# A change to a kernel

A Trainium2 kernel in raw Bass. Each change is traced through the code before it is run; then its result is given, and at the end why.

## The kernel

This version passes the check below. Parts that the changes do not touch are left out, as marked.

~~~python
from contextlib import ExitStack
from dataclasses import dataclass
import math
import concourse.bass as bass
from concourse import mybir
F32 = mybir.dt.float32
F32R = mybir.dt.float32r
I32 = mybir.dt.int32
ALU = mybir.AluOpType
# ... lines 10 to 16 stand in the diff
EXP_LO = 1.670170079024566e-05
class Shapes:
    def __init__(self, x, ctx, cos, Wq, routed_up):
        self.B, self.N, self.D = x.shape
        self.S = ctx.shape[1]
        self.HD = 2 * cos.shape[1]
        self.INNER = Wq.shape[1]
        self.PAIRS = self.INNER // P
        self.KD = self.D // P
        self.QT = self.N // P
        self.KT = self.S // P
        self.E = routed_up.shape[0]
        self.F = routed_up.shape[2]
        self.U = self.N // 2
# ... lines 31 to 37 stand in the diff
    HS = sh.S // 2
    with ExitStack() as es:
        def sb(name, shape, dt=F32):
            return es.enter_context(nc.sbuf_tensor(name, shape, dt))
        def ps(name, shape, dt=F32):
            return es.enter_context(nc.psum_tensor(name, shape, dt))
        def sem(name):
            return es.enter_context(nc.semaphore(name))
        ident, tabs, wo, ones, gb = (keep[n] for n in ("ident", "tabs", "wo", "ones", "gb"))
        w_all, wv, ctx_all, lats = (keep[n] for n in ("w_all", "wv", "ctx_all", "lats"))
# ... lines 48 to 56 left out
        xn = sb("xn0", [P, QT, D])
# ... lines 58 to 64 left out
        s_cc, s_const = sem("s_cc"), sem("s_const")
# ... lines 66 to 101 left out
        def _(pool):
            pool.memset(ident[:], 0.0).then_inc(s_cc, 1)
            pool.memset(neg_half[:], -0.5)
# ... lines 105 to 113 stand in the diff
                pool.wait_ge(s_xvar, i + 1)
                pool.tensor_tensor(xr[:], xve[:], neg_half[:, 0:QT], ALU.pow).then_inc(s_xrstd, 1)
        @block.vector
        def _(v):
            def moments(src, st, m, var, tiles, s_stat, s_var, at):
# ... lines 119 to 121 left out
                v.wait_ge(s_stat, 2 * at + 1)
# ... lines 123 to 126 left out
                v.wait_ge(s_stat, 2 * at + 2)
                v.tensor_tensor(var[:], m[:, :, 1], var[:], ALU.add).then_inc(s_var, 1)
# ... lines 129 to 185 left out
        def _(act):
# ... lines 187 to 210 left out
                scale_shift(xfull[:, k], lats[:, 0, k], tp[4 + k], 2, k).then_inc(s_xfull, 1)
# ... lines 212 to 218 stand in the diff
    def ps(name, shape, dt=F32):
        return es.enter_context(nc.psum_tensor(name, shape, dt))
    def sem(name):
        return es.enter_context(nc.semaphore(name))
    ident, tabs, wo, ones, logits, gb = (keep[n] for n in ("ident", "tabs", "wo", "ones", "logits", "gb"))
    w_all, wv, ctx_all, lats = (keep[n] for n in ("w_all", "wv", "ctx_all", "lats"))
    cosT, sinT = tabs[:, 0], tabs[:, 1]
    w, ctxs = [w_all[:, i] for i in range(2)], [ctx_all[:, h] for h in range(2)]
    LAST = B - 1
    STEPS = KT
    PROBS = 4
# ... lines 230 to 282 left out
    probs = sb("probs", [P, PROBS, 2, N])
# ... lines 284 to 286 left out
    q_all, qT = sb("q_split", [P, 4, N], F32R), sb("qT", [P, N])
    q_split = [q_all[:, 2 * i:2 * i + 2] for i in range(2)]
    sums = sb("sums", [P, 6, N])
    p_sum, u_sb = [sums[:, 2 * i:2 * i + 2] for i in range(2)], [sums[:, 4 + i] for i in range(2)]
    x_all = sb("x_all", [P, 3, QT, D])
    x_in, x_out, xn = (x_all[:, i] for i in range(3))
    stage_all = sb("stage", [P, 2, 2, N], F32R)
    stage = [stage_all[:, i] for i in range(2)]
    v1 = sb("v_nat1", [P, KT, 2 * P])
    v_nat = [v0, v1]
    whole_all = sb("whole", [P, 2, N])
    whole = [whole_all[:, i] for i in range(2)]
# ... lines 299 to 311 left out
    scores = [ps(f"scores{i}", [P, 2, N]) for i in range(2)]
    sum_ps = ps("sum_ps", [P, 2, N])
    proj = [ps(f"proj{i}", [P, N]) for i in range(2)]
# ... lines 315 to 345 left out
    s_stage = [sem(f"s_stage{i}") for i in range(2)]
    s_start = sem("s_start")
    s_lg, s_lgout = sem("s_lg"), sem("s_lgout")
# ... lines 349 to 355 stand in the diff
                slot(b, p)
        for p in range(PAIRS):
            slot(LAST, p)
    def sync(sp, shared_weights, first_rows):
        def load_w(p, i):
            sp.dma_start(w[i].rearrange("p a b k n -> p (a b k n)").bitcast(F32),
                         wpack[p]).then_inc(s_w[i], 16)
# ... lines 363 to 365 left out
        def load_lat(b):
            sp.dma_start(lats[:].rearrange("p a k n -> p (a k n)").bitcast(F32), latT[b]).then_inc(s_lat, 16)
# ... lines 368 to 463 left out
        def finish():
            store_norm(LAST, B + 1, LAST * NORMS + 2)
            for k in range(KD):
# ... lines 467 to 475 stand in the diff
            pool.memset(u_sb[i], 0.0)
        pool.memset(probs[:, STEPS - 2 - PROBS:], 0.0)
# ... lines 478 to 482 left out
        def rstd(i, n):
# ... lines 484 to 491 stand in the diff
            elif p < NORMS:
                rstd(p, b * NORMS + (p + 1))
# ... lines 494 to 502 stand in the diff
            n = 0
# ... lines 504 to 508 left out
        def project(i, to, which, rows):
            products(proj[to][:], lambda a, k: w[i][:, which, a, k],
                     lambda m, k: rows[:, m, k]).then_inc(s_proj, 1)
# ... lines 512 to 560 left out
        def slot(b, p):
            G = p * STEPS
# ... lines 563 to 658 left out
        return dict(sums=last_sums, out=last_out, rows=last_rows, route=last_route)
# ... lines 660 to 794 left out
        return dict(values=last_values, norm=last_norm, rows=last_rows, logits=last_logits)
# ... lines 796 to 975 left out
        return dict(sums=last_sums, out=last_out, rows=last_rows)
    done = dict(
        proj=(s_proj, uses_before(B, 0) + 2 + KD), out=(s_out, 16 * (B + 1)), xn=(s_xnout, 16 * (B + 2)),
        stage=[(s, 16 * (4 * LAST + 3)) for s in s_stage], klo=(s_klo, B * PAIRS), craw=(s_craw, 16 * (2 * LAST + 1)),
        xraw=(s_xraw, 16 * B), pv=(s_pv, B * PAIRS * STEPS + PROBS), scores=(s_scores, B * PAIRS * STEPS), exp=(s_exp, B * PAIRS * STEPS + 2),
        add=(s_add, B * PAIRS * STEPS + PROBS), u=(s_u, B * PAIRS + 2), last=(s_last, 1), o=(s_o, B * PAIRS + 3),
        v0=(s_pv, (B * PAIRS - 2) * STEPS + PROBS), lo=(s_lo, LAST * len(STAGED) + 4),
        lg=(s_lg, B + 1), lgout=(s_lgout, B + 2), rows_out=(s_out, 16 * B), parts=[(s, 16 * (4 * LAST + 2)) for s in s_stage],
        yev=(s_yev, y_before(B, 0) + 3), projout=(s_projout, act_before(B, 0) + KD), den=(s_den, B * PAIRS + 1))
    loads = [(s_rw, 16), (s_lat, 16 * LAST)] + [(s_ctx[i], 16 * LAST) for i in range(2)] + [(s_w[i], 16 * (3 + 4 * LAST)) for i in range(2)]
    return dict(sync=sync, gpsimd=gpsimd, tensor=tensor, scalar=scalar, vector=vector, sizes=sizes, psum=(scores, sum_ps, proj), done=done,
                loads=loads)
@dataclass
class Tile:
# ... lines 990 to 996 left out
    batch: object = None
    parts: object = None
    @property
# ... lines 1000 to 1024 stand in the diff
        rest = size - sum(math.prod(shape[1:]) for _, shape in shapes)
        if rest:
            mem.enter_context(nc.sbuf_tensor(f"after_{shapes[-1][0]}", [P, rest], F32))
        return tensors
    W = 2 * KD * F
    AT = att["sizes"]
# ... lines 1031 to 1036 left out
    acc2, acc3 = over(AT["wo"], ("acc2", [P, QT, D]), ("acc3", [P, QT, D]))
    xT0, = over(AT["k_two"], ("xT0", [P, 2, KD, N]), dt=F32R)
    hid = over(AT["k_rope"], ("hid0", [P, N]), ("hid1", [P, N]))
    hid_split = over(AT["ctx_raw"], ("hid_split0", [P, 2, N]), dt=F32R) + over(AT["x_raw"], ("hid_split1", [P, 2, N]), dt=F32R)
    hid_split += over(AT["v0"], ("hid_split2", [P, 2, N]), ("hid_split3", [P, 2, N]), dt=F32R)
# ... lines 1042 to 1055 stand in the diff
        size = math.prod(shape)
        ap = raw[1][n][:, used[n]:used[n] + size]
        used[n] += size
        assert used[n] <= KD * F
        if len(shape) == 1:
            return ap
# ... lines 1062 to 1106 stand in the diff
    s_whi, s_wlo = sem("f_whi"), sem("f_wlo")
    s_tr = sem("f_tr")
    s_xhi, s_xlo = sem("f_xhi"), sem("f_xlo")
    s_up = sem("f_up")
# ... lines 1111 to 1118 stand in the diff
    s_out = sem("f_out")
    def shared(b):
        return Tile(T=b, c0=FT * b, u=b % 2, wu=0, batch=b, parts=b // 2)
    def big(k, i):
        return Tile(T=k * 2 + (HEAD + i), c0=k * (2 * FT) + FT * (HEAD + i), u=i, wu=1 - i, r=k * 2 + i, k=k)
    def small(k, i):
        return Tile(T=k * 2 + (HEAD + BIG + i), c0=k * FT + (FT * (HEAD + BIG) + 4 * i), u=i, wu=1 - i, half=True,
                    r=k * 2 + (BIG + i), k=k + BIG // 2)
    def late(n):
        return Tile(T=HEAD + ROUTED + n, c0=FT * (HEAD + BIG + n) + 4 * SMALL, u=(ROUTED + n) % 2, wu=1 - ROUTED % 2,
                    r=ROUTED + n, k=(ROUTED + n) // 2,
                    batch=HEAD + n, parts=HEAD // 2)
# ... lines 1131 to 1135 left out
        first = [shared(b) for b in range(HEAD)] + [big(0, 0), big(0, 1)]
# ... lines 1137 to 1146 left out
        last = [small(SMALL // 2 - 1, 0), small(SMALL // 2 - 1, 1), small(SMALL // 2, 0), late(0), late(1), None, None]
# ... lines 1148 to 1170 left out
    def split_shared(which, eng, n):
# ... lines 1172 to 1175 left out
        whole, to = raw[0][m][:, 512 * q:512 * q + 1024], (up, down)[m][0]
        high, low = to[:, 0, 512 * q:512 * q + 1024], to[:, 1, 512 * q:512 * q + 1024]
        if which == "high":
            if c % 4 == 0:
                eng.wait_ge((s_rawup, s_rawdown)[m][0], 16)
            eng.activation(high, whole, ACT.Copy).then_inc(s_whi, 2)
        else:
            eng.wait_ge(s_whi, c + 2)
            eng.tensor_tensor(low, whole, high.bitcast(F32), ALU.subtract).then_inc(s_wlo, 2)
    def sync(sp, finish):
# ... lines 1186 to 1196 stand in the diff
            load_acc(b)
        finish()
# ... lines 1199 to 1209 stand in the diff
                for n in range(2, HEAD):
                    load_acc(n)
            if b == 2:
                sp.wait_ge(s_table, 1)
                sp.wait_ge(s_wlo, FT)
                for i in range(2):
# ... lines 1216 to 1241 stand in the diff
        load_down(ROUTED % 2, shared_down[0])
        for n in range(LATE):
# ... lines 1244 to 1253 stand in the diff
        for b in range(B):
# ... lines 1255 to 1266 left out
        for name in ("out", "xn"):
            sp.wait_ge(*done[name])
        for s, n in done["stage"] + att["loads"]:
            sp.wait_ge(s, n)
    def gpsimd(pool, tail):
        def constants():
            pool.wait_ge(*done["pv"])
            pool.wait_ge(*done["add"])
# ... lines 1275 to 1290 stand in the diff
        for s in range(POOL_LOW):
            pool.wait_ge(s_hhi, s + 1)
            pool.tensor_tensor(hid_split[s % 4][:, 1], hid[s % 2][:], hid_split[s % 4][:, 0].bitcast(F32),
                               ALU.subtract).then_inc(s_hlo, 1)
            if s == 0:
# ... lines 1296 to 1335 stand in the diff
                pe.wait_ge(*done[name])
            pe.wait_ge(s_const, 1)
            pe.wait_ge(s_both, 1)
# ... lines 1339 to 1344 stand in the diff
                pe.wait_ge(s_hhi, read)
# ... lines 1346 to 1355 left out
        def down_product(t, f):
            pe.wait_ge(s_hlo, t.c0 + (f + 1))
            if f == 0:
                if not isinstance(t.T, int) or t.T > 0:
                    pe.wait_ge(s_y, t.T)
                if own_weights(t):
                    pe.wait_ge(s_wlo, t.r * FT + 2 * FT)
                elif t.batch == 0:
                    pe.wait_ge(s_wlo, FT)
                    pe.wait_ge(*done["u"])
                    pe.wait_ge(*done["last"])
            hs = hid_split[f % 4]
            for h in range(2 if t.half else 1):
                g = 2 * f + h if t.half else f
                for q in range(QT // 2 if t.half else QT):
                    at = U * h + q * P
                    for n, (hpart, wp) in enumerate(((0, 0), (1, 0), (0, 1))):
                        last = pe.matmul(yp[:, q], hs[:, hpart, at:at + P], down[t.wu][:, wp, g * D:(g + 1) * D],
# ... lines 1374 to 1382 stand in the diff
                for q in range(QT // 2 if t.half else QT):
                    to = tp[0][:, 2 * kd + q] if t.half else tp[kd][:, q]
                    last = pe.transpose(to, rows[t.u][:, q, kd * P:(kd + 1) * P], ident[:])
            last.then_inc(s_tr, 1)
        pe.wait_ge(*done["exp"])
        pe.wait_ge(s_wlo, FT // 2)
# ... lines 1389 to 1392 left out
        def body(t, n, m):
            rows_next = n is not None and n.parts is None
# ... lines 1395 to 1400 stand in the diff
                    tail["out"]()
                if t.batch == 0 and f == 4:
# ... lines 1403 to 1412 left out
                pe.wait_ge(s_part[n.u], 16 * n.parts + 16)
# ... lines 1414 to 1419 stand in the diff
        tiles(pe, body)
    def scalar(act, tail):
# ... lines 1422 to 1429 left out
        for name in ("klo", "craw", "xraw", "v0"):
            act.wait_ge(*done[name])
# ... lines 1432 to 1473 left out
    def vector(v, tail):
        step = [0]
        def then(ins):
            step[0] += 1
            ins.then_inc(s_r, 1)
            v.wait_ge(s_r, step[0])
# ... lines 1480 to 1501 left out
        v.tensor_tensor(probs, logits[:], over_e(mx), ALU.subtract).then_inc(s_maxed, 1)
# ... lines 1503 to 1507 left out
        v.wait_ge(s_const, 1)
        e_bc = e_less[:].unsqueeze(1).broadcast_to((P, NT, E))
        for n in range(2):
# ... lines 1511 to 1514 left out
            then(v.tensor_reduce(best[n], tmp, AX.X, ALU.min))
            then(v.tensor_tensor(sel[n], over_e(best[n]), e_bc, ALU.is_equal))
# ... lines 1517 to 1523 stand in the diff
        flat = "p e t -> p (e t)"
        then(v.tensor_tensor_scan(run.rearrange(flat), ones_e, counts_et.rearrange(flat), 0.0, ALU.mult, ALU.add))
        v.tensor_copy(count[:, 0:1], run[:, 0, NT - 1:NT])
        then(v.tensor_tensor(count[:, 1:E], run[:, 1:E, NT - 1], run[:, 0:E - 1, NT - 1], ALU.subtract))
        def steps_below(dst, to, n):
            then(v.tensor_tensor(many[:, :, 0:n], count.unsqueeze(2).broadcast_to((P, E, n)), to, ALU.is_gt))
            then(v.tensor_reduce(dst, many[:, :, 0:n], AX.X, ALU.add))
# ... lines 1531 to 1587 stand in the diff
        def split_rows(n, t):
            if n.half:
                whole = [tp[0].rearrange("p (k q) c -> p k (q c)", k=KD)]
# ... lines 1591 to 1595 left out
        def high_rows(n, t):
            v.wait_ge(s_tr, n.r + 1)
# ... lines 1598 to 1602 left out
        def low_rows(n, t, i):
            whole, parts = split_rows(n, t)
            v.wait_ge(s_xhi, n.r + 1)
# ... lines 1606 to 1619 stand in the diff
                    v.wait_ge(s_y, late(1).T)
# ... lines 1621 to 1628 left out
        def body(t, n, m):
            wide = 2 if t.half else 1
            if isinstance(t.T, int) and t.T in (0, 1):
# ... lines 1632 to 1639 stand in the diff
# ... lines 1640 to 1644 left out
                if c < FT // 2 and own_weights(n):
# ... lines 1646 to 1653 stand in the diff
            if t.batch is not None:
# ... lines 1655 to 1660 left out
    return dict(sync=sync, gpsimd=gpsimd, tensor=tensor, scalar=scalar, vector=vector, shared_weights=shared_weights,
                first_rows=first_rows, split_shared=split_shared)
def build(nc, x, ctx_1024, cos, sin, lat_g, lat_b, ctx_g, ctx_b, Wq, Wkv, Wo, bo,
          shared_up, shared_down, routed_up, routed_down, router_w, out):
    sh = Shapes(x, ctx_1024, cos, Wq, routed_up)
    KD, PAIRS, B, N, D = sh.KD, sh.PAIRS, sh.B, sh.N, sh.D
    def dram(name, shape):
        return nc.dram_tensor(name, shape, F32, kind="Internal").ap()
    wpack = dram("wpack", (PAIRS, P, 2 * 2 * KD * P))
    ctxT = dram("ctx_parts", (B, P, 2 * KD * sh.S))
    latT = dram("lat_parts", (B, P, 2 * KD * N))
# ... lines 1672 to 1678 stand in the diff
    with ExitStack() as es:
        def sb(name, shape, dt=F32):
# ... lines 1681 to 1698 stand in the diff
            finish = att["sync"](sp, lambda: ffn["shared_weights"](sp), lambda: ffn["first_rows"](sp))
            ffn["sync"](sp, finish)
# ... lines 1701 to 1724 left out
        args.append(nc.dram_tensor(name, a.shape, mybir.dt.from_np(a.dtype), kind="ExternalInput").ap())
# ... lines 1726 to 1728 left out
~~~

## The check

Each version is built for the chip and then run in the instruction-level simulator with its race detector on. The run must end, and the outputs must be finite and agree with the reference within bounds. A version can fail by a data race, a semaphore race, a deadlock, NaN or inf, wrong values, a read of memory that it has not written, or a refusal by the build. The simulator fills memory that was never written with NaN and refuses most reads of bytes that still belong to an earlier tile.

## Change 1, to the kernel above

~~~diff
--- before.py
+++ after.py
@@ -10,7 +10,6 @@
 ACT = mybir.ActivationFunctionType
 AX = mybir.AxisListType
 P = 128
-ZERO = 325
 EPS = 1e-5
 CLIP = 11.0
 EXP_HI = 59874.141715197816
@@ -31,7 +30,7 @@
         self.UNITS = (2 * self.B * self.N + self.E * (self.U - 1)) // self.U
         self.BIG = (2 * self.B * self.N // self.U - self.E) // 2
         self.SMALL = self.UNITS - 2 * self.BIG
-        self.DW = self.D + 4
+        self.COLS = self.QT * self.BIG + self.QT // 2 * self.SMALL
         assert 2 * self.HD == P and self.KD == 2 and self.N == 512 and self.KT == 8 and self.PAIRS == 8
 def prepare(nc, sh, x, ctx_in, cos, sin, lat_g, lat_b, ctx_g, ctx_b, Wq, Wkv, Wo, wpack, keep):
     KD, KT, QT, PAIRS, D = sh.KD, sh.KT, sh.QT, sh.PAIRS, sh.D
@@ -105,9 +104,8 @@
             pool.memset(ones[:], 1.0)
             pool.wait_ge(s_cc, 1)
             pool.affine_select(out=ident[:], in_=ident[:], compare_op=ALU.not_equal, fill=1.0, base=0,
-                               pattern=[[-1, P]], channel_multiplier=1).then_inc(s_cc, 1)
-            pool.wait_ge(s_cc, 2)
-            pool.memset(keep["zero"][:], 0.0).then_inc(s_const, 1)
+                               pattern=[[-1, P]], channel_multiplier=1).then_inc(s_const, 1)
+            pool.wait_ge(s_const, 1)
             pool.wait_ge(s_cvar, 1)
             pool.tensor_tensor(r[:], ve[:], neg_half[:], ALU.pow).then_inc(s_crstd, 1)
             for i in range(2):
@@ -212,7 +210,7 @@
             act.wait_ge(s_w[2], 16)
             for k in range(KD):
                 act.activation(wv_part(0, k), wv_raw(k), ACT.Copy).then_inc(s_hi, 1)
-def attention(nc, sh, es, mem, x, ctx_in, bo, router_w, wpack, ctxT, latT, start, xn_d, xnT, xs, den_d, rden_d, keep):
+def attention(nc, sh, es, mem, x, ctx_in, bo, router_w, wpack, ctxT, latT, start, xn_d, xnT, den_d, rden_d, keep):
     KD, KT, QT, PAIRS, D, B, N, S, HD, E = sh.KD, sh.KT, sh.QT, sh.PAIRS, sh.D, sh.B, sh.N, sh.S, sh.HD, sh.E
     def sb(name, shape, dt=F32):
         return mem.enter_context(nc.sbuf_tensor(name, shape, dt))
@@ -349,7 +347,6 @@
     s_rw = sem("s_rw")
     s_out = sem("s_out")
     s_xnout = sem("s_xnout")
-    s_zero = sem("s_zero")
     def batches(eng, slot):
         with nc.Fori(0, LAST, engines=[eng.engine], hint_back_edge=True) as b:
             for p in range(PAIRS):
@@ -467,9 +464,6 @@
                 store_stage(B, "t", k, 2 + k)
         return finish
     def gpsimd(pool):
-        flat = xs.rearrange("r d -> (r d)").rearrange("(c p z) -> c p z", p=P, z=ZERO)
-        PARTS = flat.shape[0] // B
-        assert PARTS * B == flat.shape[0] and PARTS <= PAIRS
         pool.memset(neg_half[:], -0.5)
         for i in range(2):
             pool.memset(p_sum[i], 1.0)
@@ -484,8 +478,6 @@
             pool.wait_ge(s_nvar, n)
             pool.tensor_tensor(n_rstd[i][:], n_var[i][:], neg_half[:], ALU.pow).then_inc(s_nrstd, 1)
         def slot(b, p):
-            if p < PARTS:
-                pool.dma_start(flat[b * PARTS + p], keep["zero"][:]).then_inc(s_zero, 16)
             if last(b):
                 if p == NORMS - 1:
                     rstd(NORMS - 1, result_norm(b))
@@ -494,9 +486,7 @@
         batches(pool, slot)
         def last_rstd():
             rstd(NORMS - 1, LAST * NORMS + 2)
-        def zeroed():
-            pool.wait_ge(s_zero, 16 * flat.shape[0])
-        return dict(last_rstd=last_rstd, zeroed=zeroed)
+        return dict(last_rstd=last_rstd)
     def tensor(pe):
         pe.sem_inc(s_pv, PROBS - 2)
         def products(out, stationary, moving):
@@ -1000,25 +990,24 @@
     def steps(self):
         return 4 if self.half else 8
 def expert_tables(sh, sb):
-    QT, NT, ROUTED = sh.QT, sh.B * sh.QT, sh.BIG + sh.SMALL
-    return (sb("spare", [P, QT]), sb("aside", [P, QT]), sb("whither", [P, QT]), [sb(f"dest{i}", [P, QT], I32) for i in range(2)],
-            sb("e_less", [P, sh.E]), sb("meta", [P, NT, sh.DW - sh.D]), [sb(f"gate{i}", [P, NT]) for i in range(2)],
-            [sb(f"idx{i}", [P, NT], I32) for i in range(2)], sb("tile_u", [P, ROUTED]), sb("tile_e", [P, ROUTED]),
-            sb("tile_ei", [P, ROUTED], I32), sb("tile_at", [P, ROUTED], I32))
-def experts(nc, sh, es, mem, att, start, xn_d, xnT, xs, ys, shared_up, shared_down, routed_up, routed_down, out, ident, logits, tables):
+    NT, ROUTED = sh.B * sh.QT, sh.BIG + sh.SMALL
+    return (sb("e_less", [P, sh.E]), [sb(f"gate{i}", [P, NT]) for i in range(2)], sb("source", [P, sh.COLS], I32),
+            sb("dest", [P, sh.COLS], I32), sb("tile_e", [P, ROUTED]), sb("tile_ei", [P, ROUTED], I32))
+def experts(nc, sh, es, mem, att, start, xn_d, xnT, ys, shared_up, shared_down, routed_up, routed_down, out, ident, logits, tables):
     KD, QT, D, B, N, E, F = sh.KD, sh.QT, sh.D, sh.B, sh.N, sh.E, sh.F
-    U, UNITS, BIG, SMALL, DW = sh.U, sh.UNITS, sh.BIG, sh.SMALL, sh.DW
+    U, BIG, SMALL, COLS = sh.U, sh.BIG, sh.SMALL, sh.COLS
     FT = F // P
     NT = B * QT
     LATE = 2
     HEAD = B - LATE
     ROUTED = BIG + SMALL
-    LIFT = 64
+    SECOND = 2 * B * N
+    GROUP = 8
     POOL_LOW = 2 * FT - 1
     KU = B * N // U
     def sem(name):
         return es.enter_context(nc.semaphore(name))
-    spare, aside, whither, dest, e_less, meta, gate, idx, tile_u, tile_e, tile_ei, tile_at = tables
+    e_less, gate, source, dest, tile_e, tile_ei = tables
     done = att["done"]
     def over(size, *shapes, dt=F32):
         tensors = [mem.enter_context(nc.sbuf_tensor(name, shape, dt)) for name, shape in shapes]
@@ -1042,14 +1031,19 @@
     raw[1] = over(AT["probs"], ("raw10", [P, KD * F]), ("raw11", [P, KD * F]))
     up[1], = over(AT["k_split"], ("up1", [P, 2, KD * F]), dt=F32R)
     down[1], = over(AT["o"], ("down1", [P, 2, KD * F]), dt=F32R)
-    rows = over(AT["q_all"], ("rows0", [P, QT, DW]), ("rows1", [P, QT, DW]))
-    pair = over(AT["sums"], ("pair0", [P, 2 * QT * DW])) + over(AT["x_all"], ("pair1", [P, 2 * QT * DW]))
+    rows = over(2 * QT * D, ("rows0", [P, QT, D]), ("rows1", [P, QT, D]))
+    at_col1, = over(AT["q_all"] - 2 * QT * D, ("at_col1", [P, 2, 2, COLS]), dt=F32R)
+    pair = over(2 * QT * D, ("pair0", [P, 2 * QT * D]))
+    at_row, = over(AT["sums"] - 2 * QT * D, ("at_row", [P, GROUP, P]), dt=F32R)
+    pair += over(2 * QT * D, ("pair1", [P, 2 * QT * D]))
+    at_col0, = over(AT["x_all"] - 2 * QT * D, ("at_col0", [P, GROUP - 2, 2, COLS]), dt=F32R)
+    at_col = [at_col0[:, i] for i in range(GROUP - 2)] + [at_col1[:, i] for i in range(2)]
     y_sb = over(AT["stage"], ("y_sb0", [P, QT, D]), ("y_sb1", [P, QT, D]))
     acc0, acc1 = over(AT["v1"], ("acc0", [P, QT, D]), ("acc1", [P, QT, D]))
     acc4, = over(AT["whole"], ("acc4", [P, QT, D]))
     acc5, = over(AT["xn_T"], ("acc5", [P, QT, D]))
     xT = [xT0, xT1]
-    acc = [t[:] for t in (acc0, acc1, acc2, acc3, acc4, acc5)] + [t[:, :, 0:D] for t in rows]
+    acc = [t[:] for t in (acc0, acc1, acc2, acc3, acc4, acc5)] + [t[:] for t in rows]
     scores, sum_ps, proj = att["psum"]
     used = [0, 0]
     def routing(shape, n=0):
@@ -1062,45 +1056,43 @@
         return ap.rearrange("p (a b) -> p a b", b=shape[1])
     gat = [t[:, 0:2 * QT * D].rearrange("p (t n d) -> p t n d", n=2, d=D) for t in pair + raw[1 - ROUTED % 2]]
     GATS = len(gat)
-    stage = [t[:] for t in rows] + [t[:, h * QT * DW:(h + 1) * QT * DW].rearrange("p (t d) -> p t d", d=DW)
-                                    for t in pair for h in range(2)]
-    STAGES = len(stage)
     tri, all_ones, ones_e = routing([P], 1), routing([P], 1), routing([E * NT], 1)
     unit_steps, two_steps = routing([E, KU], 1), routing([E, KU // 2], 1)
     big_no, small_no = routing([BIG, E], 1), routing([SMALL, E], 1)
-    probs = routing([NT, E])
+    row_no, col_no, spare = routing([P], 1), routing([COLS], 1), routing([QT * (COLS // QT + 1)], 1)
+    number = routing([QT], 1)
     mx, tot, rtot = routing([NT], 1), routing([NT], 1), routing([NT], 1)
-    below, tmp = routing([NT, E]), routing([NT, E])
+    probs_flat, below_flat, tmp_flat = routing([NT * E]), routing([NT * E]), routing([NT * E])
+    probs, below, tmp = (flat.rearrange("p (a b) -> p a b", b=E) for flat in (probs_flat, below_flat, tmp_flat))
+    hit, hit2 = (flat[:, 0:ROUTED * E].rearrange("p (a b) -> p a b", b=E) for flat in (below_flat, tmp_flat))
+    second, token, empty = (probs_flat[:, n * COLS:n * COLS + COLS] for n in range(3))
     sel = [routing([NT, E]) for n in range(2)]
     best = [routing([NT], 1) for n in range(2)]
-    both = routing([NT, E])
+    both_flat = routing([NT * E])
+    both = both_flat.rearrange("p (a b) -> p a b", b=E)
     counts_et = routing([E, NT])
     run = routing([E, NT])
     pos = routing([NT, E], 1)
-    posf = routing([NT], 1)
+    posf, row_of, col_of = routing([2, NT], 1), routing([2, NT], 1), routing([2, NT], 1)
     count, base = routing([E], 1), routing([E], 1)
     units, twos = routing([E], 1), routing([E], 1)
-    u_end, t_end, s_end = routing([E], 1), routing([E], 1), routing([E], 1)
-    u_at, t_at, s_at = routing([E], 1), routing([E], 1), routing([E], 1)
+    t_end, s_end = routing([E], 1), routing([E], 1)
+    t_at, s_at = routing([E], 1), routing([E], 1)
     taken, rest = routing([E], 1), routing([E], 1)
-    big_a, small_a = routing([E], 1), routing([E], 1)
-    hit, hit2 = routing([ROUTED, E], 1), routing([ROUTED, E], 1)
-    many = routing([E, KU], 1)
+    in_big, to_small = routing([E], 1), routing([E], 1)
+    many = both_flat[:, 0:E * KU].rearrange("p (a b) -> p a b", b=KU)
     hp = [scores[i // 2][:, i % 2] for i in range(4)]
     yp = sum_ps[:].rearrange("p h (t d) -> p (h t) d", d=D)
     tp = [bank[:].rearrange("p (t c) -> p t c", c=P) for bank in proj]
     rank_ps = [bank[:, 0:NT * E] for bank in proj]
+    turned = proj[1][:, 0:2 * COLS]
     s_cc, s_const = sem("f_cc"), sem("f_const")
     s_acc = [sem(f"f_acc{b}") for b in range(B)]
     s_r = sem("f_r")
     s_maxed, s_re = sem("f_maxed"), sem("f_re")
     s_both, s_rm = sem("f_both"), sem("f_rm")
-    s_idx, s_table = sem("f_idx"), sem("f_table")
-    s_stage = [sem(f"f_stage{i}") for i in range(STAGES)]
-    s_again = [sem(f"f_again{i}") for i in range(B - STAGES)]
-    s_scat = [sem(f"f_scat{i}") for i in range(STAGES)]
-    s_meta = sem("f_meta")
-    s_scatall = sem("f_scatall")
+    s_table, s_source = sem("f_table"), sem("f_source")
+    s_places, s_rowhot, s_colhot, s_entered = sem("f_places"), sem("f_rowhot"), sem("f_colhot"), sem("f_entered")
     s_rawup, s_rawdown = [sem(f"f_rawup{i}") for i in range(2)], [sem(f"f_rawdown{i}") for i in range(2)]
     s_part = [sem(f"f_part{i}") for i in range(2)]
     s_rows = [sem(f"f_rows{i}") for i in range(2)]
@@ -1111,8 +1103,7 @@
     s_hhi, s_hlo = sem("f_hhi"), sem("f_hlo")
     s_dn = sem("f_dn")
     s_y = sem("f_y")
-    s_addr, s_dest = sem("f_addr"), sem("f_dest")
-    s_back, s_free = sem("f_back"), sem("f_free")
+    s_back, s_free = [sem(f"f_back{i}") for i in range(2)], sem("f_free")
     s_gat = [sem(f"f_gat{i}") for i in range(GATS)]
     s_half = sem("f_half")
     s_comb = sem("f_comb")
@@ -1186,11 +1177,6 @@
         load_up, load_down, load_part, load_acc = loaders(sp)
         def expert(r):
             return sp.value_load(tile_ei[0:1, bass.ds(r, 1)], min_val=0, max_val=E - 1)
-        def row_of(r, half):
-            return sp.value_load(tile_at[0:1, bass.ds(r, 1)], min_val=0, max_val=(UNITS if half else UNITS - 2) * U)
-        def load_rows(at, i, half):
-            n = QT // 2 if half else QT
-            sp.dma_start(rows[i][:, 0:n], xs[bass.ds(at, n * P)].rearrange("(p t) d -> p t d", p=P)).then_inc(s_rows[i], 16)
         sp.wait_ge(*done["pv"])
         sp.wait_ge(*done["rows_out"])
         for b in range(2):
@@ -1199,11 +1185,6 @@
         for b in range(HEAD - 2):
             sp.wait_ge(s_up, FT * (b + 1))
             load_part(b + 2, b % 2)
-            if b == 0:
-                for name in ("scores", "den", "o", "proj", "out", "xn", "lg"):
-                    sp.wait_ge(*done[name])
-                for i in range(STAGES):
-                    sp.dma_start(stage[i][:, :, 0:D], xn_d[i].rearrange("(p t) d -> p t d", p=P)).then_inc(s_stage[i], 16)
             if b == 1:
                 for name in ("proj", "lg", "lo"):
                     sp.wait_ge(*done[name])
@@ -1216,26 +1197,19 @@
                     e = expert(i)
                     load_up(i, routed_up[e])
                     load_down(i, routed_down[e])
-        sp.wait_ge(s_scatall, 1)
-        for i in range(2):
-            load_rows(row_of(i, False), i, False)
-        def refill(r, i, half):
+        def refill(r, i):
             sp.wait_ge(s_wlo, r * FT + (FT + FT // 2))
             e = expert(r + 2)
-            at = row_of(r + 2, half)
             load_up(i, routed_up[e])
             sp.wait_ge(s_wlo, r * FT + 2 * FT)
             load_down(i, routed_down[e])
-            sp.wait_ge(s_tr, r + 1)
-            sp.wait_ge(s_dest, r + 1)
-            load_rows(at, i, half)
         with sp.Fori(0, BIG // 2 - 1) as k:
             for i in range(2):
-                refill(k * 2 + i, i, False)
+                refill(k * 2 + i, i)
         with sp.Fori(0, SMALL // 2) as k:
             for i in range(2):
-                refill(k * 2 + (BIG - 2 + i), i, True)
-        refill(ROUTED - 3, 0, True)
+                refill(k * 2 + (BIG - 2 + i), i)
+        refill(ROUTED - 3, 0)
         sp.wait_ge(s_wlo, FT * ROUTED - FT // 2)
         load_up(ROUTED % 2, shared_up[0])
         sp.wait_ge(s_wlo, FT * ROUTED)
@@ -1244,10 +1218,10 @@
             sp.wait_ge(s_up, small(SMALL // 2, 0).c0 if n == 0 else late(0).c0)
             load_part(HEAD + n, (ROUTED + n) % 2)
         sp.wait_ge(s_tr, ROUTED)
-        sp.wait_ge(s_dest, ROUTED)
         for b in range(HEAD, B):
             load_acc(b)
-        sp.wait_ge(s_back, 64 * BIG + 32 * SMALL)
+        for i in range(2):
+            sp.wait_ge(s_back[i], 32 * BIG + 32 * ((SMALL + 1 - i) // 2))
         sp.wait_ge(s_wlo, FT * ROUTED + FT)
         def store(b):
             sp.dma_start(out[b].rearrange("(p t) d -> p t d", p=P), acc[b]).then_inc(s_out, 16)
@@ -1275,16 +1249,17 @@
             pool.memset(tri, 1.0)
             pool.memset(all_ones, 1.0)
             pool.memset(ones_e, 1.0)
-            pool.memset(meta[:, :, 2:], 0.0)
-            def number(dst, pattern, base=0, per_partition=0):
+            def count_up(dst, pattern, base=0, per_partition=0):
                 return pool.iota(dst, pattern=pattern, base=base, channel_multiplier=per_partition, allow_small_or_imprecise_dtypes=True)
-            number(e_less[:], [[1, E]], base=-E)
-            number(meta[:, :, 0], [[2 * N, B], [2, QT]], base=2, per_partition=2 * QT)
-            number(spare[:], [[2, QT]], base=2 * (B * N + 1), per_partition=2 * QT)
-            number(unit_steps, [[0, E], [U, KU]])
-            number(two_steps, [[0, E], [2 * U, KU // 2]], base=U)
-            number(big_no, [[1, BIG], [0, E]])
-            number(small_no, [[1, SMALL], [0, E]]).then_inc(s_cc, 1)
+            count_up(e_less[:], [[1, E]], base=-E)
+            count_up(number, [[1, QT]], per_partition=QT)
+            count_up(spare, [[0, COLS // QT + 1], [2, QT]], base=2 * (B * N + 1), per_partition=2 * QT)
+            count_up(row_no, [[1, P]])
+            count_up(col_no, [[1, COLS]])
+            count_up(unit_steps, [[0, E], [U, KU]])
+            count_up(two_steps, [[0, E], [2 * U, KU // 2]], base=U)
+            count_up(big_no, [[1, BIG], [0, E]])
+            count_up(small_no, [[1, SMALL], [0, E]]).then_inc(s_cc, 1)
             pool.wait_ge(s_cc, 1)
             pool.affine_select(out=tri, in_=tri, compare_op=ALU.is_gt, fill=0.0, base=0,
                                pattern=[[1, P]], channel_multiplier=-1).then_inc(s_const, 1)
@@ -1296,40 +1271,43 @@
                 constants()
             if s == 2:
                 tail["last_rstd"]()
-        tail["zeroed"]()
-        pool.wait_ge(s_idx, 1)
-        for b in range(B):
-            i = b % STAGES
-            if b < STAGES:
-                pool.wait_ge(s_stage[i], 16)
-            else:
-                pool.wait_ge(s_again[i], 16)
-            pool.tensor_copy(stage[i][:, :, D:], meta[:, b * QT:(b + 1) * QT]).then_inc(s_meta, 1)
-            pool.wait_ge(s_meta, b + 1)
-            for t in range(QT):
-                for n in range(2):
-                    pool.indirect_dma_start(xs, bass.IndirectOffsetOnAxis(ap=idx[n][:, b * QT + t:b * QT + t + 1], axis=0),
-                                            stage[i][:, t], None).then_inc(s_scat[i], 16)
-            if 1 <= b <= B - STAGES:
-                nxt = b - 1 + STAGES
-                pool.wait_ge(s_scat[b - 1], 16 * 2 * QT)
-                pool.dma_start(stage[b - 1][:, :, 0:D], xn_d[nxt].rearrange("(p t) d -> p t d", p=P)).then_inc(s_again[b - 1], 16)
-        for i in range(STAGES):
-            pool.wait_ge(s_scat[i], 16 * 2 * QT * (1 + (i < B - STAGES)))
-        pool.sem_inc(s_scatall, 1)
+        pool.wait_ge(*done["den"])
+        pool.wait_ge(s_places, 1)
+        for g in range(2 * NT):
+            c, n = g // 2, g % 2
+            if g >= GROUP:
+                pool.wait_ge(s_entered, g - GROUP + 1)
+            pool.tensor_scalar(at_row[:, g % GROUP], row_no, row_of[:, n, c:c + 1], None, ALU.is_equal).then_inc(s_rowhot, 1)
+        for name in ("scores", "xn"):
+            pool.wait_ge(*done[name])
+        pool.wait_ge(s_source, 1)
+        normed = xn_d.rearrange("b n d -> (b n) d")
+        def columns(t):
+            first = QT * t.r if not t.half else QT * BIG + QT // 2 * (t.r - BIG)
+            return range(first, first + (QT // 2 if t.half else QT))
+        def gather(t):
+            for q, c in enumerate(columns(t)):
+                pool.indirect_dma_start(rows[t.u][:, q], None, normed,
+                                        bass.IndirectOffsetOnAxis(ap=source[:, c:c + 1], axis=0)).then_inc(s_rows[t.u], 16)
+        def give_back(t):
+            pool.wait_ge(s_y, t.T + 1)
+            for q, c in enumerate(columns(t)):
+                pool.indirect_dma_start(ys, bass.IndirectOffsetOnAxis(ap=dest[:, c:c + 1], axis=0),
+                                        y_sb[t.u][:, q], None).then_inc(s_back[t.u], 16)
+        routed = [big(r // 2, r % 2) for r in range(BIG)] + [small(j // 2, j % 2) for j in range(SMALL)]
         pool.sem_inc(s_free, 2)
-        def give_back(t):
-            pool.wait_ge(s_dest, t.r + 1)
-            pool.wait_ge(s_y, t.T + 1)
-            for q in range(QT // 2 if t.half else QT):
-                pool.indirect_dma_start(ys, bass.IndirectOffsetOnAxis(ap=dest[t.u][:, q:q + 1], axis=0),
-                                        y_sb[t.u][:, q], None).then_inc(s_back, 16)
-            pool.wait_ge(s_back, 64 * (t.r + 1) if not t.half else 64 * BIG + 32 * (t.r + 1 - BIG))
-            pool.sem_inc(s_free, 1)
-        for r in range(BIG):
-            give_back(big(r // 2, r % 2))
-        for j in range(SMALL):
-            give_back(small(j // 2, j % 2))
+        for t in routed[0:2]:
+            gather(t)
+        back = [0, 0]
+        for t in routed:
+            if t.r + 2 < ROUTED:
+                pool.wait_ge(s_tr, t.r + 1)
+                gather(routed[t.r + 2])
+            give_back(t)
+            if t.r > 0:
+                pool.wait_ge(s_back[1 - t.u], back[1 - t.u])
+                pool.sem_inc(s_free, 1)
+            back[t.u] += 16 * len(columns(t))
     def tensor(pe, tail):
         def rank_rows():
             for name in ("projout", "yev", "lgout"):
@@ -1339,6 +1317,11 @@
             for bank, m in zip(rank_ps, (tri, all_ones)):
                 last = pe.matmul(bank, m, both.rearrange("p t e -> p (t e)"), start=True, stop=True)
             last.then_inc(s_rm, 1)
+        def enter(group):
+            for g in range(GROUP * group, GROUP * group + GROUP):
+                pe.wait_ge(s_rowhot, g + 1)
+                pe.wait_ge(s_colhot, g + 1)
+                pe.matmul(turned, at_row[:, g % GROUP], at_col[g % GROUP].rearrange("p a c -> p (a c)"), start=g == 0, stop=g == 2 * NT - 1).then_inc(s_entered, 1)
         def up_product(t, f):
             read = t.c0 + (f - 3)
             if not isinstance(read, int) or read > 0:
@@ -1374,9 +1357,12 @@
                                          start=g == 0 and n == 0 and q % 2 == 0, stop=g == FT - 1 and n == 2, skip_group_check=True)
             last.then_inc(s_dn, 1)
         def transpose_rows(t):
-            pe.wait_ge(s_rows[t.u], t.k * 16 + 16)
+            if t.half:
+                pe.wait_ge(s_rows[t.u], t.k * 32 + (16 * BIG + 32))
+            else:
+                pe.wait_ge(s_rows[t.u], t.k * 64 + 64)
             if isinstance(t.r, int) and t.r == 0:
-                pe.wait_ge(s_idx, 1)
+                pe.wait_ge(s_source, 1)
             else:
                 pe.wait_ge(s_xlo, t.r)
             for kd in range(KD):
@@ -1395,6 +1381,8 @@
             if rows_next and t.half:
                 transpose_rows(n)
             for f in range(2, t.steps):
+                if t.batch == 2:
+                    enter(f - 2)
                 up_product(t, f)
                 down_product(t, f - 2)
                 if t.batch == 0 and f == 2:
@@ -1414,6 +1402,8 @@
             if own_weights(n):
                 pe.wait_ge(s_wlo, n.r * FT + (FT + FT // 2))
             for f in range(2):
+                if t.batch == 2:
+                    enter(FT - 2 + f)
                 if n is not None:
                     up_product(n, f)
                 down_product(t, t.steps - 2 + f)
@@ -1517,7 +1507,6 @@
             if n == 0:
                 then(v.scalar_tensor_tensor(below, sel[0], -2.0, probs, ALU.mult, ALU.add))
         v.tensor_tensor(both, sel[0], sel[1], ALU.add).then_inc(s_both, 1)
-        then(v.tensor_scalar(meta[:, :, 1], best[0], float(E), None, ALU.add))
         v.wait_ge(s_rm, 1)
         counts = rank_ps[1].rearrange("p (t e) -> p e t", e=E)
         then(v.tensor_copy(counts_et, counts))
@@ -1531,57 +1520,75 @@
         def scan(dst, src):
             then(v.tensor_tensor_scan(dst, ones_e[:, 0:E], src, 0.0, ALU.mult, ALU.add))
         steps_below(units, unit_steps, KU)
-        scan(u_end, units)
-        then(v.tensor_tensor(u_at, u_end, units, ALU.subtract))
-        then(v.tensor_scalar(base, u_at, float(U), None, ALU.mult))
+        steps_below(twos, two_steps, KU // 2)
+        scan(t_end, twos)
+        then(v.tensor_tensor(t_at, t_end, twos, ALU.subtract))
+        then(v.tensor_scalar(taken, t_at, -1.0, float(BIG), ALU.mult, ALU.add))
+        then(v.scalar_tensor_tensor(taken, taken, 0.0, twos, ALU.max, ALU.min))
+        then(v.scalar_tensor_tensor(rest, taken, -2.0, units, ALU.mult, ALU.add))
+        scan(s_end, rest)
+        then(v.tensor_tensor(s_at, s_end, rest, ALU.subtract))
+        then(v.tensor_scalar(base, t_at, float(2 * U), None, ALU.mult))
+        then(v.scalar_tensor_tensor(in_big, taken, float(2 * U), base, ALU.mult, ALU.add))
+        then(v.scalar_tensor_tensor(to_small, s_at, float(U), in_big, ALU.mult, ALU.subtract))
+        then(v.tensor_scalar(to_small, to_small, float(2 * U * BIG), None, ALU.add))
         then(v.tensor_tensor(base[:, 1:E], base[:, 1:E], run[:, 0:E - 1, NT - 1], ALU.subtract))
         then(v.tensor_tensor(run, run, counts_et, ALU.subtract))
         then(v.tensor_tensor(run, run, base.unsqueeze(2).broadcast_to((P, E, NT)), ALU.add))
         then(v.tensor_tensor(pos, rank_ps[0].rearrange("p (t e) -> p t e", e=E),
                              run.rearrange("p e t -> p t e"), ALU.add))
+        then(v.tensor_tensor(tmp, pos, in_big.unsqueeze(1).broadcast_to((P, NT, E)), ALU.is_ge))
+        then(v.tensor_tensor(tmp, tmp, to_small.unsqueeze(1).broadcast_to((P, NT, E)), ALU.mult))
+        then(v.tensor_tensor(pos, pos, tmp, ALU.add))
         for n in range(2):
             then(v.tensor_tensor(tmp, sel[n], pos, ALU.mult))
-            then(v.tensor_reduce(posf, tmp, AX.X, ALU.add))
-            last = v.tensor_copy(idx[n][:], posf)
-            if n == 0:
-                then(last)
-        last.then_inc(s_idx, 1)
+            then(v.tensor_reduce(posf[:, n], tmp, AX.X, ALU.add))
+        whole, part = source[:, 0:2 * NT], dest[:, 0:2 * NT]
+        then(v.tensor_copy(whole, posf.rearrange("p n t -> p (n t)")))
+        then(v.tensor_scalar(part, whole, 7, None, ALU.arith_shift_right))
+        then(v.tensor_copy(col_of.rearrange("p n t -> p (n t)"), part))
+        then(v.tensor_scalar(part, whole, P - 1, None, ALU.bitwise_and))
+        v.tensor_copy(row_of.rearrange("p n t -> p (n t)"), part).then_inc(s_places, 1)
+        for name in ("scores", "proj", "out", "xn"):
+            v.wait_ge(*done[name])
+        def one_hots(group):
+            for g in range(GROUP * group, GROUP * group + GROUP):
+                c, n = g // 2, g % 2
+                if g >= GROUP:
+                    v.wait_ge(s_entered, g - GROUP + 1)
+                place = col_of[:, n, c:c + 1]
+                v.tensor_scalar(at_col[g % GROUP][:, 0], col_no, place, number[:, c % QT:c % QT + 1], ALU.is_equal, ALU.mult)
+                v.tensor_scalar(at_col[g % GROUP][:, 1], col_no, place, float(N * (c // QT + 1) + SECOND * n),
+                                ALU.is_equal, ALU.mult).then_inc(s_colhot, 1)
+        def read_table():
+            v.wait_ge(s_entered, 2 * NT)
+            in_batch, batch = turned[:, 0:COLS], turned[:, COLS:2 * COLS]
+            then(v.tensor_scalar(second, batch, float(SECOND), float(SECOND), ALU.is_ge, ALU.mult))
+            then(v.tensor_tensor(token, batch, second, ALU.subtract))
+            then(v.scalar_tensor_tensor(empty, token, 0.0, spare[:, 0:COLS], ALU.is_equal, ALU.mult))
+            then(v.scalar_tensor_tensor(empty, second, 1.0 / SECOND, empty, ALU.mult, ALU.add))
+            then(v.tensor_scalar(token, token, float(1 - N), 0.0, ALU.add, ALU.max))
+            then(v.tensor_tensor(token, token, in_batch, ALU.add))
+            then(v.scalar_tensor_tensor(dest[:], token, 2.0, empty, ALU.mult, ALU.add))
+            then(v.tensor_scalar(source[:], token, -1.0, 0.0, ALU.add, ALU.max))
+            v.sem_inc(s_source, 1)
+        one_hots(0)
         for s in range(POOL_LOW, 2 * FT + 2):
             v.wait_ge(s_hlo, s)
             hidden(s, s)
         shared_sum(shared(1))
-        def tables(part):
-            if part == 0:
-                steps_below(twos, two_steps, KU // 2)
-                scan(t_end, twos)
-                then(v.tensor_tensor(t_at, t_end, twos, ALU.subtract))
-                then(v.tensor_scalar(taken, t_at, -1.0, float(BIG), ALU.mult, ALU.add))
-                then(v.scalar_tensor_tensor(taken, taken, 0.0, twos, ALU.max, ALU.min))
-                then(v.scalar_tensor_tensor(rest, taken, -2.0, units, ALU.mult, ALU.add))
-            if part == 1:
-                scan(s_end, rest)
-                then(v.tensor_tensor(s_at, s_end, rest, ALU.subtract))
-                then(v.scalar_tensor_tensor(big_a, t_at, -2.0, u_at, ALU.mult, ALU.add))
-                then(v.scalar_tensor_tensor(small_a, taken, 2.0, u_at, ALU.mult, ALU.add))
-                then(v.tensor_tensor(small_a, small_a, s_at, ALU.subtract))
-                then(v.tensor_scalar(small_a, small_a, -float(LIFT), None, ALU.add))
-            if part in (2, 3):
-                lo, n, no, at, end, unit = ((0, BIG, big_no, t_at, t_end, big_a), (BIG, SMALL, small_no, s_at, s_end, small_a))[part - 2]
+        def expert_of(part):
+            if part < 2:
+                lo, n, no, at, end = ((0, BIG, big_no, t_at, t_end), (BIG, SMALL, small_no, s_at, s_end))[part]
                 own, own2 = hit[:, lo:lo + n], hit2[:, lo:lo + n]
                 def each(ap):
                     return ap.unsqueeze(1).broadcast_to((P, n, E))
                 then(v.tensor_tensor(own, each(at), no, ALU.is_le))
                 then(v.tensor_tensor(own2, each(end), no, ALU.is_gt))
                 then(v.tensor_tensor(own, own, own2, ALU.mult))
-                then(v.tensor_tensor(own2, own, each(unit), ALU.mult))
-                then(v.tensor_reduce(tile_u[:, lo:lo + n], own2, AX.X, ALU.add))
                 then(v.tensor_tensor(own2, own, each(e_less[:]), ALU.mult))
                 then(v.tensor_reduce(tile_e[:, lo:lo + n], own2, AX.X, ALU.min))
-            if part == 4:
-                then(v.scalar_tensor_tensor(tile_u[:, 0:BIG], big_no[:, :, 0], 2.0, tile_u[:, 0:BIG], ALU.mult, ALU.add))
-                then(v.tensor_tensor(tile_u[:, BIG:], tile_u[:, BIG:], small_no[:, :, 0], ALU.add))
-                then(v.tensor_scalar(tile_u[:, BIG:], tile_u[:, BIG:], float(LIFT), float(UNITS), ALU.add, ALU.min))
-                then(v.tensor_scalar(tile_at[:], tile_u[:], float(U), None, ALU.mult))
+            else:
                 then(v.tensor_scalar(tile_e[:], tile_e[:], float(E), float(E - 1), ALU.add, ALU.min))
                 then(v.tensor_copy(tile_ei[:], tile_e[:]))
                 v.sem_inc(s_table, 1)
@@ -1606,14 +1613,6 @@
             last = v.tensor_tensor(parts[i][1], whole[i], parts[i][0].bitcast(F32), ALU.subtract)
             if i == len(parts) - 1:
                 last.then_inc(s_xlo, 1)
-        def address(n):
-            q = QT // 2 if n.half else QT
-            v.wait_ge(s_free, n.r + 1)
-            mine, second = rows[n.u][:, 0:q, D], rows[n.u][:, 0:q, D + 1]
-            v.scalar_tensor_tensor(aside[:, 0:q], mine, 0.0, spare[:, 0:q], ALU.is_equal, ALU.mult)
-            v.scalar_tensor_tensor(whither[:, 0:q], second, tile_e[:, bass.ds(n.r, 1)], mine, ALU.not_equal, ALU.add).then_inc(s_addr, 1)
-            v.wait_ge(s_addr, n.r + 1)
-            v.tensor_tensor(dest[n.u][:, 0:q], whither[:, 0:q], aside[:, 0:q], ALU.add).then_inc(s_dest, 1)
         def combine(b, n):
             if n == 0:
                 if b >= HEAD:
@@ -1632,8 +1631,12 @@
                 return
             for f in range(2, t.steps + (2 if n is not None else 0)):
                 hidden(t.c0 + f, f)
-                if t.batch == 2 and f - 2 < 5:
-                    tables(f - 2)
+                if t.batch == 2 and f - 1 < FT:
+                    one_hots(f - 1)
+                if t.batch == 3 and f == 2:
+                    read_table()
+                if t.batch == 3 and f - 3 in range(3):
+                    expert_of(f - 3)
                 rows_next = n is not None and n.parts is None
                 if rows_next and f == (2 if t.half else 4):
                     high_rows(n, t)
@@ -1646,8 +1649,6 @@
                     low_weights(n.u, n.wu, c + FT // 2, wide, n.r * FT + FT)
                 if c >= FT // 2 and own_weights(m):
                     low_weights(m.u, m.wu, c - FT // 2, wide, m.r * FT + FT)
-                if rows_next and f == t.steps + 1:
-                    address(n)
                 if is_late(t) and (t.batch - HEAD, f) in COMBINE:
                     half = COMBINE.index((t.batch - HEAD, f))
                     combine(half // 2, half % 2)
@@ -1672,7 +1673,6 @@
     start = dram("result_start", (B, N, D))
     xn_d = dram("normed", (B, N, D))
     xnT = dram("normedT", (B, P, 2 * KD * N))
-    xs = dram("sorted_rows", ((sh.UNITS + 1) * sh.U, sh.DW))
     ys = dram("returned_rows", (2 * (B * N + 1) + 2 * N, D))
     den_d = dram("den_rows", (4, N // 2))
     rden_d = dram("rden_rows", (4, N // 2))
@@ -1681,18 +1681,18 @@
             return es.enter_context(nc.sbuf_tensor(name, shape, dt))
         ident = sb("ident", [P, P])
         logits = sb("logits", [P, B * sh.QT, sh.E])
-        ones, zero, gb = sb("ones", [P, sh.HD]), sb("zero", [P, ZERO]), sb("gb", [P, 4, KD])
+        ones, gb = sb("ones", [P, sh.HD]), sb("gb", [P, 4, KD])
         tables = expert_tables(sh, sb)
         with ExitStack() as mem:
             def sb1(name, shape, dt=F32):
                 return mem.enter_context(nc.sbuf_tensor(name, shape, dt))
-            keep = dict(ident=ident, logits=logits, ones=ones, zero=zero, gb=gb, wv=sb1("wv", [P, PAIRS // 2, 2, KD, 2 * P], F32R),
+            keep = dict(ident=ident, logits=logits, ones=ones, gb=gb, wv=sb1("wv", [P, PAIRS // 2, 2, KD, 2 * P], F32R),
                         ctx_all=sb1("ctx_all", [P, 2, 2, KD, sh.S // 2], F32R), lats=sb1("lats", [P, 2, KD, N], F32R),
                         w_all=sb1("w_all", [P, 2, 2, 2, KD, P], F32R), tabs=sb1("tabs", [P, 2, sh.S]), wo=sb1("wo", [P, PAIRS, D]))
             prepare(nc, sh, x, ctx_1024, cos, sin, lat_g, lat_b, ctx_g, ctx_b, Wq, Wkv, Wo, wpack, keep)
-            att = attention(nc, sh, es, mem, x, ctx_1024, bo, router_w, wpack, ctxT, latT, start, xn_d, xnT, xs, den_d, rden_d, keep)
+            att = attention(nc, sh, es, mem, x, ctx_1024, bo, router_w, wpack, ctxT, latT, start, xn_d, xnT, den_d, rden_d, keep)
         mem = es.enter_context(ExitStack())
-        ffn = experts(nc, sh, es, mem, att, start, xn_d, xnT, xs, ys, shared_up, shared_down, routed_up, routed_down, out, ident, logits, tables)
+        ffn = experts(nc, sh, es, mem, att, start, xn_d, xnT, ys, shared_up, shared_down, routed_up, routed_down, out, ident, logits, tables)
         block = es.enter_context(nc.Block())
         @block.sync
         def _(sp):
~~~

### Trace

1. Hunks in order.
- Constants, Shapes: ZERO and DW go, COLS comes.
- prepare: `s_const` moves onto the affine_select.
- attention: the zero fill of `xs` and `s_zero` go.
- expert_tables: new `source`, `dest` [P, COLS].
- Overlays: `rows` lose 4 columns; `at_row`, `at_col0`, `at_col1` enter the sums, x_all and q_all space.
- routing: aliases, `turned` in proj[1]; new semaphores, `s_back` doubled.
- sync: row loads, stage loads and their waits go.
- gpsimd: one-hots, gathers, overlapped returns.
- tensor: `enter`, new `s_rows` waits.
- vector: positions, one-hots, `read_table`, `expert_of`; `address` goes.
- build: `xs` and `zero` go.

2. Sizes. KD=2 gives D=256; N=512, QT=4. Eight `acc` entries give B=8, so NT=32 and U=256. FT=8 fits `steps` of 8. E is not printed; E=8 gives UNITS=39, BIG=12, SMALL=15, ROUTED=27, COLS=78. `routing` asserts at most 2048 per half. Half 0: 768+512+256+256+256 = 2048, exactly. Half 1: 512+192+216 (numbers), 128+78+80+4, 96+64+256, 192, 96 = 1914. Both fit.

3. Overlays. `sums` is 6*512=3072 = 2048 (pair0) + 8*128 (`at_row`), exact. `x_all` is 3072; after 2048, 1024 remain for 6*2*78=936. `at_col1` needs 312 beyond 2048 in "q_all". The old rows needed 2*4*260=2080, more than q_split's 2048, so that size covers something beyond q_split; qT stands beside it, which gives 2560. The sizes dict is left out; with 2560 the space suffices.

4. Do earlier readers end before the overlays are written? `at_row` lies on u_sb. Pool waits `done["den"]` and `s_places`. The latter follows the routing logits and rank products, hence the last attention output that used u_sb. `at_col` lies on xn and qT; Vector waits `("scores", "proj", "out", "xn")`. Rows lie on q_split; Pool waits scores and xn, and xn also covers the DRAM source. Closed by those waits.

5. prepare: `affine_select(...).then_inc(s_const, 1)` follows the ident memset through `s_cc`; its consumers still wait for 1.

6. Positions. For count 600, twos=1, units=3, rest=1: 512 slots and one small. `in_big = taken*512 + t_at*512`, then `to_small = s_at*256 - in_big + 6144`. A position past in_big becomes 6144 + s_at*256 + excess, column 48 onward, which equals `QT*BIG`. `base` loses the running count only after in_big reads it. Row and column come from `& 127` and `>> 7` on int32. Correct.

7. Table values. `number` is 4p+q, at most 511; batch values are multiples of 512 up to 24*512, and the hot rows hold 1. These need few mantissa bits, so float32r rounding should not harm them. In `read_table`, token 512*(b+1) becomes 512b+1, plus the in-batch index; dest is 2*(token+1)+n, matching the old meta numbering. An empty slot gets source 0 and a spare row, at most 8194+1016+6=9216, below 9218. In bounds.

8. Aliases. `many` covers `both`, but follows `v.wait_ge(s_rm, 1)`. `hit` (216 of 256) covers below and tmp after their last use. second, token, empty are 234 of 256 of probs, dead by then. `source` and `dest` serve as scratch for 64 columns; `read_table` rewrites them after `s_entered` 64, which follows Pool's use of `s_places`.

9. PSUM accumulation. Does `turned` lose bits? Start is set at g==0 only, and during batch 2 other products go to scores and sum_ps. The Trainium skill's PSUM page makes first_mm clear a whole bank; proj[1] has no other group then. The rank read precedes colhot. The first row transposes wait `s_source`, after Vector's read of the bank. Closed.

10. Does the handshake deadlock? PE runs groups 0..5 at f=2..7 and 6, 7 in the tail. Vector makes group 0 before tile 2, then group f-1 after hidden f, f=2..8. PE f=3 needs group 1, made after hidden 2, which needs PE f=2 only. Tail f=1 needs group 7, made after hidden 8, which needs the next tile's product 0, issued at tail f=0. The ring wait at g=8 is `s_entered` 1, already met by group 0. Pool runs the same ring after its 15 low halves. No cycle.

11. SP waits `s_table` at b==2, after load_part(4). The table comes at batch 3, f=5; part 3 came at b==1. Expert splits begin in batch 4, so no cycle. raw[1] is overwritten only after the table, when routing data is dead. The removed SP waits leave "proj", "lg", "lo" before the acc loads; the early start rows are covered by `rows_out`, and the last two loads follow `s_tr`. Their exact reader lists are partly left out.

12. Row counts. Big k waits 64k+64, four gathers of 16 each. The first small has t.k=6: 192+192+32=416 = 384+32. `gather(r+2)` follows `s_tr` r+1, so neither a row buffer nor a count is shared by two live tiles. Final s_back: 384+256 for i=0 and 384+224 for i=1, matching 8 and 7 smalls.

13. Returns. Was `s_free` guarding y_sb through `address`? That wait goes, while the semaphore stays; the y_sb writer is in left-out lines, so its wait is not visible. The counts stay compatible: after tile r, `s_free` is 2+r with tiles up to r-1 returned. Tile r's evacuation needs tile r-2, released in iteration r-1. No deadlock.

14. Can two scatters now meet in `ys`? Real slots have distinct rows. Spare rows depend on p and c%4. Formerly each tile's return was waited for; now `give_back(t)` is issued before `s_back[1 - t.u]`. Adjacent smalls use c%4 of {0,1} and {2,3}, so they differ. Two adjacent bigs that are both partly empty would write the same spare rows unordered. The DMA page promises no order between DMAs. Nobody reads those rows, so values are safe; a race report depends on the routing and on whether the detector sees the actual indirect rows. With about 1024 rows per expert, adjacent bigs are mostly a full one and a partial one. This remains open.

15. Weighing: arithmetic, counts, waits and space close. The riskiest new access is the overlapped spare-row scatter, possible only for some counts; next is the unseen y_sb wait. The likelier forecast is a pass, with a data race as the main alternative.

Verdict before the run: it passes the check (chance of passing: 66 in 100).

### Result

The version passed the check. It also gave the right result on a Trainium2 chip.

## Why change 1 passed

A near version failed with a semaphore race:

~~~text
SemaphoreRace: Pool (I-1344) waits for semaphore $219 f_back >= 64, which can be met by Pool (I-1307) (incremented it to 16), Pool (I-1310) (incremented it to 32), Pool (I-1313) (incremented it to 48), Pool (I-1316) (incremented it to 64) and also by Pool (I-1333) (incremented it to 80), Pool (I-1336) (incremented it to 96), Pool (I-1339) (incremented it to 112), Pool (I-1342) (incremented it to 128): on hardware the wait may pass after either.
~~~

From that version to this one:

~~~diff
--- before.py
+++ after.py
@@ -1104,5 +1104,5 @@
     s_dn = sem("f_dn")
     s_y = sem("f_y")
-    s_back, s_free = sem("f_back"), sem("f_free")
+    s_back, s_free = [sem(f"f_back{i}") for i in range(2)], sem("f_free")
     s_gat = [sem(f"f_gat{i}") for i in range(GATS)]
     s_half = sem("f_half")
@@ -1221,5 +1221,6 @@
         for b in range(HEAD, B):
             load_acc(b)
-        sp.wait_ge(s_back, 64 * BIG + 32 * SMALL)
+        for i in range(2):
+            sp.wait_ge(s_back[i], 32 * BIG + 32 * ((SMALL + 1 - i) // 2))
         sp.wait_ge(s_wlo, FT * ROUTED + FT)
         def store(b):
@@ -1293,10 +1294,10 @@
             for q, c in enumerate(columns(t)):
                 pool.indirect_dma_start(ys, bass.IndirectOffsetOnAxis(ap=dest[:, c:c + 1], axis=0),
-                                        y_sb[t.u][:, q], None).then_inc(s_back, 16)
+                                        y_sb[t.u][:, q], None).then_inc(s_back[t.u], 16)
         routed = [big(r // 2, r % 2) for r in range(BIG)] + [small(j // 2, j % 2) for j in range(SMALL)]
         pool.sem_inc(s_free, 2)
         for t in routed[0:2]:
             gather(t)
-        back = 0
+        back = [0, 0]
         for t in routed:
             if t.r + 2 < ROUTED:
@@ -1305,7 +1306,7 @@
             give_back(t)
             if t.r > 0:
-                pool.wait_ge(s_back, back)
+                pool.wait_ge(s_back[1 - t.u], back[1 - t.u])
                 pool.sem_inc(s_free, 1)
-            back += 16 * len(columns(t))
+            back[t.u] += 16 * len(columns(t))
     def tensor(pe, tail):
         def rank_rows():
~~~

The easiest place to break is the returns to `ys`. The change issues `give_back(t)` before waiting for the previous tile, so two tiles' scatters are in flight together.

In the near version both used one `s_back`. Tile 0's four scatters bring it to 64, and tile 1's four, already issued, to 128. The wait for 64 can therefore be met partly by tile 1's increments. The message shows this: `f_back >= 64`, with 16 to 64 from one set of four and 80 to 128 from the other. If the left-out writer of `y_sb` waits on `s_free`, it could then rewrite `y_sb` while a scatter still reads it.

The passing lines are `.then_inc(s_back[t.u], 16)` and `pool.wait_ge(s_back[1 - t.u], back[1 - t.u])`. Consecutive tiles alternate `u` (BIG is 12, even). Each semaphore's tile is waited for in full before Pool issues the next tile's scatters on it. The last waits in `sync`, 640 and 608, equal 384+256 and 384+224.

The rule is in the message and in the Trainium skill's DMA page: a wait for an earlier set of DMAs must not be on a semaphore that a later set, already in flight, also increments, unless the later set's increments are ordered after those the wait counts. The four scatters of one tile may share one, because only their full total is waited for. The old kernel's single `s_back` was safe because it waited for each tile's full total (`64 * (t.r + 1)` for a big tile) before the next tile's scatters.

The trace in hindsight. The forecast was right. The decision rested on steps 12 to 14. Step 12 checked the `s_back` totals, and step 13 the `s_free` order. Neither asked whether two tiles in flight share an increment count, which was the near version's fault; the trace argued such separation only for `s_rows`.

Step 3 (the size of `q_all`), step 11 (reader lists, expert splits) and step 13 (the `y_sb` writer) rested on left-out lines. The pass settles the space. For this input no race was reported on the spare rows of step 14 or on `y_sb`; other routings are not run, and the overlap of spare rows from two partly empty tiles stays open there. The chip gave the right result.

To carry over. When a change lets one tile's DMAs be issued before the previous tile's are waited for, and the previous tile's are still waited for on their own, check that the later set's increments are ordered after the earlier set's, or that the two sets count on different semaphores and each semaphore's full total is waited for before it is used again.
